# A change to a kernel

A Trainium2 kernel in raw Bass. Each change is traced through the code before it is run; then its result is given, and at the end why.

## The inputs

The reference program's inputs, by name, type and shape:

~~~text
x: float32 [50000, 128]
src: int32 [25000]
dst: int32 [25000]
L0_gnn_W1: float32 [128, 256]
L0_gnn_b1: float32 [256]
L0_gnn_W2: float32 [256, 128]
L0_gnn_b2: float32 [128]
L1_gnn_W_msg: float32 [128, 128]
L1_gnn_b_msg: float32 [128]
L1_gnn_W_att: float32 [256, 1]
L1_gnn_b_att: float32 [1]
L1_gnn_W_ih: float32 [384, 128]
L1_gnn_b_ih: float32 [384]
L1_gnn_W_hh: float32 [384, 128]
L1_gnn_b_hh: float32 [384]
L1_gnn_gamma: float32 [128]
L1_gnn_beta: float32 [128]
~~~

## The kernel

This version passes the check below. Parts that the changes do not touch are left out, as marked.

~~~python
from contextlib import ExitStack
import concourse.bass as bass
import numpy as np
from concourse import mybir
N = 50000
E = 25000
D = 128
P = 128
J = 4
GN = J * P
NG = -(-N // GN)
NP = NG * GN
NT = NG * J
TAIL = N - (NG - 1) * GN
U = 4
KEPT = 58
FREE = NG - KEPT
FIRST_COLS = 7 * J
PAIRS = 5
STEPPED = 2
OH_SLOTS = 2
ET = -(-E // P)
BATCHES = ET // (2 * PAIRS)
REST = ET // 2 - BATCHES * PAIRS
EP = ET * P
EL = EP + P
DM = D + 2
FAST_COLS = ((0, 128), (128, 192), (320, 192))
W = len(FAST_COLS)
WT = W * NG
WIDE = 2 * P
BACK = max(at % P for at, n in FAST_COLS)
LATE = NG - 4
GATES_OF_SLOT = [len(range(first, LATE + 2, 4)) for first in (4, 2)]
GATES = sum(GATES_OF_SLOT)
OWN_ROWS = NG - 2
AD_CHUNKS = [min(P, NT - at) for at in range(0, NT, P)]
NOWHERE = 1000.0
PAD_DST = 65535
SKIP = 1 << 20
SURE = 1e30
LN_EPS = 1e-5
BN_EPS = 1e-5
ALU = mybir.AluOpType
ACT = mybir.ActivationFunctionType
AX_X = mybir.AxisListType.X
# ... lines 47 to 51 left out
    def __init__(self, cols, wide, spans, parts, landings):
        self.cols = cols
        self.wide, self.spans, self.parts = wide, spans, parts
        self.landings = landings
    def gathered(self, n, g):
        per_group = 16 * self.landings
        return g.dma(4, self.landings) + per_group * n * groups_of_slot(g.slot(4), 4)
def tiles_of(at, n):
    return range(at // P, -(-(at + n) // P))
SLOW = Mode([(P * j, P) for j in range(J)], P, [(0, P)] * J, [[(j, 0)] for j in range(J)], 1)
FAST = Mode(FAST_COLS, WIDE, [(at - P * tiles_of(at, n)[0], P * len(tiles_of(at, n))) for at, n in FAST_COLS],
            [[(w, P * (j - tiles_of(at, n)[0])) for w, (at, n) in enumerate(FAST_COLS) if j in tiles_of(at, n)] for j in range(J)], W)
class Group:
    def __init__(self, i, c, kept=None, unroll=U):
        self.i, self.c, self.unroll = i, c, unroll
        self.index = i * unroll + c
        self.fixed = isinstance(i, int)
        self.kept = self.index >= FREE if self.fixed else kept
    def slot(self, k):
        return self.c % k
    def done(self):
        return self.i * self.unroll + (self.c + 1)
    def freed(self, k):
        return self.i * self.unroll + (self.c + 1 - k)
    def gate_early(self):
        return self.c % 2 == 0 and not (self.fixed and not 2 <= self.index < LATE + 2)
    def gate(self):
        return self.i * (self.unroll // 2) + self.c // 2
    def gate_slot(self):
        return self.c // 2 % 2
    def gate_dma(self):
        return 16 * (self.i * (self.unroll // 4) + (self.c // 2 - 1) // 2 + 1)
    def gate_dma_freed(self):
        return 16 * (self.i * (self.unroll // 4) + (self.c // 2 - 1) // 2)
    def pairs(self):
        return self.i * (self.unroll // 2) + (self.c + 1) // 2
    def dma(self, k, n=1):
        return self.i * (16 * n * (self.unroll // k)) + 16 * n * (self.c // k + 1)
    def dma_freed(self, k, n=1):
        return self.i * (16 * n * (self.unroll // k)) + 16 * n * (self.c // k)
class Turn(Group):
    def __init__(self, i, c):
        super().__init__(i, c, unroll=8)
        self.turn = self.index
        self.kept = self.turn >= 2 * FREE or c % 2 == 1 if self.fixed else c % 2 == 1
        if self.fixed and self.turn >= 2 * FREE:
            self.index = self.turn
        else:
            self.index = i * 4 + c // 2 + (FREE if self.kept else 0)
    def fetched(self):
        return Group(self.i, self.c // 2, unroll=4)
def groups_of_slot(u, k):
    return len(range(u, NG, k))
def wait_all_dmas(eng, slots, n=1, groups=NG):
    for u, sem in enumerate(slots):
        eng.wait_ge(sem, 16 * n * len(range(u, groups, len(slots))))
def wait(eng, sem, value):
    if isinstance(value, int) and value <= 0:
        return
    eng.wait_ge(sem, value)
def in_register(eng, value):
    return value if isinstance(value, int) else eng.to_reg(value)
def run_pass(eng, step, lag, kept_only=False, unroll=U):
    def at(i, u, kept=None):
        def group_of(stage_lag):
            g = Group(i, u - stage_lag, kept, unroll)
            return None if g.fixed and not (FREE if kept_only else 0) <= g.index < NG else g
        return group_of
    first, border, last = -(-(lag + unroll) // unroll), FREE // unroll, NG // unroll
    if not kept_only:
        for t in range(first * unroll):
            step(at(t // unroll, t % unroll))
        with eng.Fori(first, border) as i:
            for u in range(unroll):
                step(at(i, u, False))
# ... lines 127 to 131 left out
    for t in range(last * unroll, NG + lag):
        step(at(t // unroll, t % unroll))
def run_turns(eng, step, lag):
    def at(i, u):
        def turn_of(stage_lag):
            t = Turn(i, u - stage_lag) if not isinstance(i, int) else Turn(*divmod(i * 8 + u - stage_lag, 8))
            return None if t.fixed and not 0 <= t.turn < NG else t
        return turn_of
    first, last = -(-(lag + 8) // 8), 2 * FREE // 8
    for t in range(first * 8):
        step(at(t // 8, t % 8))
    with eng.Fori(first, last) as i:
        for u in range(8):
            step(at(i, u))
    for t in range(last * 8, NG + lag):
        step(at(t // 8, t % 8))
def build_gnn(nc, x, xT, src, dst, w1, b1, w2, b2, wmsg, bmsg, watt, batt, wih, bih, whh, bhh, gamma, beta, out):
    ctx = ExitStack()
    with ctx:
        def sb(name, shape, dt=F32):
            return ctx.enter_context(nc.sbuf_tensor(name, shape, dt))
        def sem(name):
            return ctx.enter_context(nc.semaphore(name))
        def sems(name, k):
            return [sem(f"{name}{u}") for u in range(k)]
        XP = nc.dram_tensor("XP", [NG, P, J * D], F32).ap()
        G2 = nc.dram_tensor("G2", [NG, P, J * D], F32).ap()
        MT = nc.dram_tensor("MT", [NG, P, J * DM], F32).ap()
        SUM = nc.dram_tensor("SUM", [NG, P, J * D], F32).ap()
        SUMM = nc.dram_tensor("SUMM", [NG, P, J * DM], F32).ap()
        OWN = nc.dram_tensor("OWN", [NG, P, J * D], F32).ap()
        YT = nc.dram_tensor("YT", [NG, P, GN], F32).ap()
        HT = nc.dram_tensor("HT", [FREE, P, GN], F32).ap()
        HN = nc.dram_tensor("HN", [FREE, P, GN], F32).ap()
        HR = nc.dram_tensor("HR", [NG, P, GN], F32).ap()
        AD = nc.dram_tensor("AD", [NG, J, P], F32).ap()
        DQ = nc.dram_tensor("DQ", [NG, J, P], F32).ap()
# ... lines 169 to 175 left out
        def group_of_table(table, g):
            return table[bass.ds(g.index, 1)].rearrange("a p n -> (a p) n")
        def row_of_group(table, g):
            return table[bass.ds(g.index, 1)].rearrange("a j p -> a (j p)").to_broadcast([P, GN])
        bank = [ctx.enter_context(nc.psum_tensor(f"bank{b}", [P, 512], F32)) for b in range(8)]
# ... lines 181 to 183 left out
        after = sb("after", [P, P])
# ... lines 185 to 200 left out
        ROWI = sb("ROWI", [P, WT], I32)
        LOC = sb("LOC", [P, J * NG])
        WD = sb("WD", [P, J * NG])
        DINV = sb("DINV", [P, NT])
        DSQ = sb("DSQ", [P, NT])
        slow_i = sb("slow_i", [P, 1], I32)
        def several(name, n, shape, dt=F32):
            return [sb(f"{name}{u}", shape, dt) for u in range(n)]
        e_src = sb("e_src", [P, ET], I32)
# ... lines 210 to 216 left out
        def two(name, shape, dt=F32):
            return [sb(f"{name}{u}", shape, dt) for u in range(2)]
        st6 = several("st6", 4, [P, J, 6])
        st_s = several("st_s", 4, [P, J])
        st_d = several("st_d", 4, [P, J])
        st_v = several("st_v", 4, [P, J])
        st_q = several("st_q", 4, [P, J])
        st_r = several("st_r", 4, [P, J])
        st_m = several("st_m", 4, [P, J])
        p_s = several("p_s", 4, [P, 2 * J])
        p_d = several("p_d", 4, [P, 2 * J])
        p_v = several("p_v", 4, [P, 2 * J])
        p_q = several("p_q", 4, [P, 2 * J])
        p_r = several("p_r", 4, [P, 2 * J])
        p_m = several("p_m", 4, [P, 2 * J])
        hsum = sb("hsum", [P, NG])
        hsq = sb("hsq", [P, NG])
        bn = sb("bn", [P, 8])
        gath = several("gath", 4, [P, J, DM])
        pst6 = [tile[:].rearrange("p j d -> p (j d)")[:, 0:2 * J * 6].rearrange("p (j s) -> p j s", s=6) for tile in gath]
        onehot = several("onehot", 2, [P, W * WIDE])
        zeros = gath[0][:].rearrange("p j d -> p (j d)")
        e_col, e_same, e_junk = (onehot[0][:, at * P:(at + 1) * P] for at in range(3))
        e_msg, e_tgt = (onehot[0][:, 3 * P + at * DM:3 * P + (at + 1) * DM] for at in range(2))
        e_sum, e_new = (onehot[1][:, at * DM:(at + 1) * DM] for at in range(2))
        keep = sb("keep", [P, KEPT * GN])
        def kept(g, at=0, n=GN):
            return keep[:, bass.ds((g.index - FREE) * GN + at, n)]
        spare = [tile[:].rearrange("p j d -> p (j d)") for tile in gath]
        spare_i = [rows.bitcast(I32) for rows in spare]
        dst_e, src_e = spare_i[0][:, 0:ET], spare_i[0][:, ET:2 * ET]
        hi_i, lo_i = spare_i[1][:, 0:ET], spare_i[1][:, ET:2 * ET]
        hi_f, lo_f = (rows.bitcast(F16)[:, 0:ET].rearrange("p (n b) -> p n b", b=2) for rows in (spare[2], spare[2][:, ET:]))
        deg = spare[3][:, 0:NT]
        win_one, win_q, win_run, win_deg = (tile[:, at:at + W * P].rearrange("p (w e) -> p w e", w=W)
                                            for tile in onehot for at in (0, W * P))
        first_steps = ExitStack()
        def early(name, shape, dt=F32):
            return first_steps.enter_context(nc.sbuf_tensor(name, shape, dt))
# ... lines 256 to 294 left out
        def names(*counts):
            left = iter(pages)
            return [[next(left)[:, 0:GN] for _ in range(n)] for n in counts]
# ... lines 298 to 303 left out
        AD_ALL = DSQ
# ... lines 305 to 307 left out
        o_t, y_late, o_h, y_soon, o_o = names(4, 4, 4, 4, 8)
# ... lines 309 to 334 left out
        a_st = sems("a_st", 4)
        a_oh, a_agg, a_xbs, a_own, a_trc, a_hid, a_relu, a_out, a_gs, a_rs = (
            sem("a_" + k) for k in "oh agg xb own trc hid relu out g r".split())
        a_xin, dq_st = sems("a_xin", 2), sem("dq_st")
        own_st = sems("own_st_in", 4)
        n_in, n_yst, n_mst = own_st, sems("n_yst", 4), sems("mst_ost", 8)
        n_oh, n_agg, n_zz, n_s6, n_sd, n_dq, n_var, n_root, n_rs, n_yy, n_tr, n_trc, n_mm, n_mc, n_adt, n_ad, n_hn, n_hk = (
            sem("n_" + k) for k in "oh agg zz s6 sd dq var root rs yy tr trc mm mc adt ad hn hk".split())
        h_st, ad_st = sems("h_st", 4), sem("ad_st")
        c_iny, c_ina, h_in = sems("c_iny", 4), sems("c_ina", 4), sems("h_in", 4)
        c_sgs, c_oh, c_agg, c_aT, c_pr, c_pz, c_pi, c_rs, c_zs, c_t1, c_t2, c_ns, c_ds, c_zd, c_hh, c_sqs = (
            sem("c_" + k) for k in "sg oh agg aT pr pz pi rs zs t1 t2 ns d zd hh sqs".split())
        n_gp, gr_copied, gr_moved = a_agg, a_gs, a_st[0:2]
        bn_v, bn_r, bn_ok = sem("bn_v"), sem("bn_r"), sem("bn_ok")
        o_iny, o_st = sems("o_iny", 4) + s_st[4:], n_mst
        o_q, o_tr, o_s6, o_sd, o_dq, o_var, o_root, o_rs, o_oo = (sem("o_" + k) for k in "q tr s6 sd dq var root rs oo".split())
        def rows_stored(k):
            return 16 * groups_of_slot(k, 4)
        W_LOADS = 15
        CONSTS = 15
        ROUND = 16 * FREE // 4
        def scaled_in(g):
            return s_all[g.slot(8) if g.kept else g.slot(4)]
        def scaled_st(g):
            return s_st[g.slot(8) if g.kept else g.slot(4)]
        def scaled_freed(g):
            first = FREE + (g.slot(8) - FREE) % 8
            return g.i * 16 - 16 * (first // 8) + (ROUND if g.slot(8) < 4 else 0) if g.kept else g.dma_freed(4)
        def scaled_stored(k):
            return 16 * len(range(FREE + (k - FREE) % 8, NG, 8))
        def wait_scaled_stored(eng):
            for k in range(8):
                eng.wait_ge(s_st[k], (ROUND if k < 4 else 0) + scaled_stored(k))
        def messages_stored(k):
            return 16 * len(range(k, NG, 8))
        def general_clear(sp, n, table, width, stored):
            flag = sp.value_load(slow_i[0:1, 0:1], min_val=0, max_val=1)
            with sp.If(flag > 0):
                stored()
                sp.wait_ge(gen["tables"], 2 + 4 * (n + 1))
                with sp.Fori(0, NG) as g:
                    sp.dma_start(table[bass.ds(g, 1)].rearrange("a p n -> (a p) n"), zeros[:, 0:J * width])\
                      .then_inc(gen["clear"], 16)
            stored()
# ... lines 379 to 400 left out
        def general_act(act, n):
            flag = act.value_load(slow_i[0:1, 0:1], min_val=0, max_val=1)
            with act.If(flag > 0):
                q = gen
                with act.Fori(0, ET) as t:
                    act.wait_ge(q["msg"], t + 1)
                    nc.scalar.activation(e_att[:, 1:2], e_att[:, 0:1], ACT.Sigmoid).then_inc(q["att"], 1)
        def general_tensor(pe, n, width, free=lambda: None):
            flag = pe.value_load(slow_i[0:1, 0:1], min_val=0, max_val=1)
            q = gen
            with pe.If(flag > 0):
                free()
                with pe.Fori(0, ET) as t:
                    pe.wait_ge(q["idx"], t + (n * ET + 1))
                    nc.tensor.transpose(bank[5][:, 0:P], e_col[:], ident[:]).then_inc(q["colT"], 1)
                    pe.wait_ge(q["same"], t + (n * ET + 1))
                    nc.tensor.matmul(bank[6][:, 0:width], e_same[:], e_msg[:, 0:width], start=True, stop=True).then_inc(q["prod"], 1)
# ... lines 418 to 459 left out
        def _(sp):
# ... lines 461 to 475 left out
            with sp.Fori(0, KEPT // 2) as i:
                for u in range(2):
                    sp.dma_start(keep[:, bass.ds(i * (2 * GN) + u * GN, GN)],
                                 x[bass.ds(i * 2 + (FREE + u), 1)].rearrange("a p n -> (a p) n")).then_inc(kept_in, 16)
            def scale(group_of):
                if (g := group_of(0)) and not g.kept:
                    k = g.slot(4)
                    if not (g.fixed and g.index < 4):
                        wait(sp, s_done, g.freed(4))
                        sp.dma_start(s_x[k], group_of_table(x, g)).then_inc(x_in[k], 16)
                if g := group_of(3):
                    done, half = in_register(sp, g.done()), in_register(sp, g.done() - FREE)
                    wait(sp, s_done, done)
                    if g.kept:
                        wait(sp, s_half, half)
                    sp.dma_start(group_of_table(XP, g), scaled_in(g)).then_inc(scaled_st(g), 16)
            run_pass(sp, scale, 3, unroll=8)
# ... lines 493 to 511 left out
            def conv_stored():
                wait_all_dmas(sp, a_st)
                wait_all_dmas(sp, own_st)
# ... lines 515 to 536 left out
            def gate_store(g):
                wait(sp, gr_copied, NG + g.gate())
                sp.dma_start(group_of_table(HR, g), n_gr[g.gate_slot()]).then_inc(gr_moved[g.gate_slot()], 16)
# ... lines 540 to 549 left out
            def stored():
                for k in range(2):
                    sp.wait_ge(gr_moved[k], rows_stored(k) + 16 * GATES_OF_SLOT[k])
                wait_all_dmas(sp, n_yst)
                wait_all_dmas(sp, n_mst)
                sp.wait_ge(ad_st, 32)
                wait_all_dmas(sp, h_st, 1, FREE)
# ... lines 557 to 562 left out
            def gru(group_of):
# ... lines 564 to 571 left out
                if g := group_of(2):
                    k = g.slot(4)
                    wait(sp, c_ds, g.freed(4))
                    wait(sp, c_pz, g.freed(4))
                    if not (g.fixed and g.index < 2):
                        sp.dma_start(c_y[k], group_of_table(YT, g)).then_inc(c_iny[k], 16)
                    if not g.kept:
                        wait(sp, c_t1, g.freed(4))
                        sp.dma_start(c_hn[k], group_of_table(HN, g)).then_inc(h_in[k], 16)
                if (g := group_of(7)) and not g.kept:
                    k = g.slot(4)
                    wait(sp, c_hh, g.done())
# ... lines 584 to 587 left out
            def final(turn_of):
                if g := turn_of(0):
                    k = g.slot(8)
                    if g.fixed and g.turn == 4:
                        sp.wait_ge(c_sgs, NG)
                    wait(sp, o_tr, g.freed(8))
                    if not g.kept:
                        sp.dma_start(o_h[k // 2], group_of_table(HT, g)).then_inc(h_in[k // 2], 16)
                    sp.dma_start(o_y[k], group_of_table(YT, g)).then_inc(o_iny[k], 16)
                if g := turn_of(14):
                    k = g.slot(8)
                    wait(sp, o_oo, g.done())
                    sp.dma_start(group_of_table(out, g), o_o[k]).then_inc(o_st[k], 16)
            run_turns(sp, final, 14)
            for k in range(8):
                sp.wait_ge(o_st[k], 2 * messages_stored(k))
        @block.gpsimd
        def _(pool):
            exact = dict(allow_small_or_imprecise_dtypes=True)
            nc.gpsimd.iota(col_h[:], [[1, NT], [0, 2]], base=0, channel_multiplier=0, **exact).then_inc(consts, 1)
            nc.gpsimd.iota(col_s[:], [[1, NT + 1]], base=-1, channel_multiplier=0, **exact).then_inc(consts, 1)
# ... lines 609 to 662 left out
            def scaled_rows_stored():
                wait_scaled_stored(pool)
            def conv_rows_stored():
                wait_all_dmas(pool, a_st)
                pool.wait_ge(a_agg, NG)
            def norm_rows_stored():
                wait_all_dmas(pool, n_yst)
                wait_all_dmas(pool, n_mst)
                pool.wait_ge(n_agg, NG)
# ... lines 672 to 689 left out
        def _(act):
# ... lines 691 to 703 left out
            act.wait_ge(dinv_ready, 1)
            def scale(group_of):
                if g := group_of(0):
                    if g.fixed and g.index == 1:
# ... lines 708 to 746 left out
            def norm(group_of):
# ... lines 748 to 750 left out
                if g := group_of(2):
                    k = g.slot(4)
                    wait(act, n_var, g.done())
                    nc.scalar.activation(st_q[k][:], st_v[k][:], ACT.Sqrt, bias=eps_sb[:, 0:1], scale=1.0 / D).then_inc(n_root, 1)
                if (g := group_of(3)) and not (g.fixed and g.index >= OWN_ROWS):
                    k = g.slot(4)
# ... lines 757 to 768 left out
            def hidden(g):
                k = g.slot(4)
                wait(act, n_hn, g.done())
                if not g.kept:
                    wait(act, h_st[k], g.dma_freed(4))
                nc.scalar.activation(kept(g) if g.kept else n_h[k], bank[6 + g.gate_slot()][:], ACT.Copy).then_inc(n_hk, 1)
                if g.gate_early() and not (g.fixed and g.index >= LATE):
                    reset_gate(g)
            def reset_gate(g):
                k = g.gate_slot()
                wait(act, n_gp, NG + g.gate())
                wait(act, gr_moved[k], rows_stored(k) + g.gate_dma_freed())
                nc.scalar.activation(n_gr[k], bank[7 - k][:], ACT.Copy).then_inc(gr_copied, 1)
# ... lines 782 to 797 left out
            def gru(group_of, mode):
                if g := group_of(4):
                    k = g.slot(2)
                    wait(act, c_pz, g.done())
                    wait(act, c_zd, g.freed(2))
                    nc.scalar.activation(c_z[k], bank_z[k][:], ACT.Sigmoid, bias=brz_sb[:, 1:2]).then_inc(c_zs, 1)
                if g := group_of(4):
                    k = g.slot(2)
                    wait(act, c_t2, g.done())
                    nc.scalar.activation(c_t[k], c_t[k], ACT.Tanh, bias=bih_sb[:, 2:3]).then_inc(c_ns, 1)
                if g := group_of(2):
                    k = g.slot(2)
# ... lines 810 to 812 left out
                if g := group_of(3):
                    k = g.slot(2)
                    wait(act, c_pr, g.done())
                    wait(act, c_hh, g.freed(2))
                    nc.scalar.activation(c_r[k], bank_r[k][:], ACT.Sigmoid, bias=brz_sb[:, 0:1]).then_inc(c_rs, 1)
                if g := group_of(0):
                    k = g.slot(4)
# ... lines 820 to 839 left out
            def batch_root():
                nc.scalar.activation(p_q[0][:, 0:1], eps_sb[:, 0:1], ACT.Sqrt)
                act.wait_ge(bn_v, 1)
                nc.scalar.activation(bn[:, 3:4], bn[:, 2:3], ACT.Sqrt, bias=eps_sb[:, 1:2]).then_inc(bn_r, 1)
            with act.If(flag < 1):
                run_pass(act, lambda group_of: gru(group_of, FAST), 5)
                batch_root()
            with act.If(flag > 0):
                run_pass(act, lambda group_of: gru(group_of, SLOW), 5)
                batch_root()
            act.wait_ge(c_hh, NG)
            wait_all_dmas(act, h_st, 2, FREE)
            def final(turn_of):
                if (g := turn_of(3)) and g.c % 2:
                    k = g.slot(8) // 2
                    wait(act, o_var, g.pairs())
                    nc.scalar.activation(p_q[k][:], p_v[k][:], ACT.Sqrt, bias=eps_sb[:, 0:1], scale=1.0 / D).then_inc(o_root, 1)
                if g := turn_of(6):
                    k = g.slot(8)
                    wait(act, o_rs, Group(g.i, g.c // 2 * 2 + 1, unroll=8).pairs())
                    wait(act, o_st[k], g.dma_freed(8) + messages_stored(k))
                    for j in range(J):
                        m = g.slot(2) * J + j
                        last = nc.scalar.activation(o_o[k][:, j * D:(j + 1) * D], bank[k][:, j * D:(j + 1) * D], ACT.Identity,
                                                    bias=p_m[k // 2][:, m:m + 1], scale=p_r[k // 2][:, m:m + 1])
                    last.then_inc(o_oo, 1)
            run_turns(act, final, 6)
        @block.vector
        def _(dve):
            count = [0]
            def link(ins):
                count[0] += 1
                ins.then_inc(dchain, 1)
                dve.wait_ge(dchain, count[0])
            nc.vector.memset(batt_sb[:, 1:2], 0.0)
            nc.vector.memset(eps_sb[:, 0:1], LN_EPS)
# ... lines 876 to 883 left out
            def one_hots(n):
                slot, at = n % OH_SLOTS, n * PAIRS
                pairs, tested = (PAIRS, PAIRS - STEPPED) if n < BATCHES else (REST, REST)
                wait(dve, oh_used, n + 1 - OH_SLOTS)
                def one_hot_pairs(made, parts, width, pairs):
                    return nc.vector.tensor_tensor(made[:, slot, 0:pairs], col_h[:, 0:width, :].unsqueeze(1).to_broadcast([P, pairs, width, 2]),
                                                   parts[:, at:at + pairs, :].unsqueeze(2).to_broadcast([P, pairs, width, 2]), ALU.is_equal)
                one_hot_pairs(oh_lo, lo_f, P, pairs)
                one_hot_pairs(oh_hi, hi_f, NT, tested).then_inc(oh_ready, 1)
# ... lines 893 to 912 left out
            def degrees(at, end):
                link(nc.vector.tensor_copy(t_b[:, at:end], bank[2][:, at:end]))
                link(nc.vector.scalar_tensor_tensor(t_a[:, at:end], bank[2][:, at + 1:end + 1], 2.0, t_b[:, at:end], ALU.add, ALU.subtract))
                nc.vector.scalar_tensor_tensor(deg[:, at:end], t_a[:, at:end], 0.5, bank[0][:, at:end], ALU.mult, ALU.add).then_inc(deg_plus, 1)
            def inverse_roots(n, at, end):
                dve.wait_ge(deg_plus, n)
                dve.wait_ge(rooted, n)
                link(nc.vector.reciprocal(DINV[:, at:end], root[:, at:end]))
                link(nc.vector.tensor_tensor(t_a[:, at:end], DINV[:, at:end], DINV[:, at:end], ALU.mult))
                link(nc.vector.tensor_tensor(t_b[:, at:end], t_a[:, at:end], deg[:, at:end], ALU.mult))
                link(nc.vector.tensor_scalar(t_a[:, at:end], t_b[:, at:end], -0.5, 1.5, ALU.mult, ALU.add))
                nc.vector.tensor_tensor(DINV[:, at:end], DINV[:, at:end], t_a[:, at:end], ALU.mult).then_inc(dinv_ready, 1)
# ... lines 925 to 931 left out
            def table_row(to, of, tmp):
                link(nc.vector.tensor_scalar(to, of, P - 1, 2, ALU.bitwise_and, ALU.logical_shift_left))
                link(nc.vector.tensor_scalar(tmp, of, 7, J - 1, ALU.logical_shift_right, ALU.bitwise_and))
                link(nc.vector.tensor_tensor(to, to, tmp, ALU.bitwise_or))
                link(nc.vector.tensor_scalar(tmp, of, 9, 9, ALU.logical_shift_right, ALU.logical_shift_left))
                link(nc.vector.tensor_tensor(to, to, tmp, ALU.bitwise_or))
            def per_window(col):
                return col[q].unsqueeze(2).to_broadcast([NG, W, P])
            def in_one_row(t, first, last):
                return t[q].rearrange("p w e -> p (w e)")[:, first:last]
# ... lines 942 to 981 left out
            nc.vector.memset(e_att[:], 0.0).then_inc(ready, 1)
            def scale(group_of):
                if g := group_of(0):
                    if g.fixed and g.index == FREE:
                        wait(dve, s_done, FREE)
                    wait(dve, scaled_st(g), scaled_freed(g))
                    for j in range(3):
                        last = nc.vector.tensor_scalar(scaled_in(g)[:, j * D:(j + 1) * D], kept(g, j * D, D),
                                                       DINV[:, bass.ds(g.index * J + j, 1)], None, ALU.mult)
                    last.then_inc(s_half, 1)
# ... lines 992 to 1014 left out
            def by_tile(rows):
                return rows.rearrange("p (j d) -> p j d", j=J)
            def both_ways(step, lag, unroll=U):
                flag = dve.value_load(slow_i[0:1, 0:1], min_val=0, max_val=1)
                with dve.If(flag < 1):
                    run_pass(dve, lambda group_of: step(group_of, FAST), lag, unroll=unroll)
                with dve.If(flag > 0):
                    run_pass(dve, lambda group_of: step(group_of, SLOW), lag, unroll=unroll)
            def column(table, g, w):
                return table[:, bass.ds(g.index + w * NG, 1)]
            def conv(group_of, mode):
                if g := group_of(2):
# ... lines 1027 to 1029 left out
                    wait(dve, a_hid, g.freed(2))
                    nc.vector.tensor_tensor(a_T[k], bank[k][:], a_t[k], ALU.add).then_inc(a_trc, 1)
                if g := group_of(0):
                    wait(dve, a_agg, g.freed(2))
# ... lines 1034 to 1037 left out
                if g := group_of(1):
                    k = g.slot(2)
                    wait(dve, a_xin[k], g.dma(2, 2))
                    wait(dve, a_trc, g.freed(2))
                    nc.vector.tensor_tensor(a_t[k], a_xt[k], a_dq[k], ALU.mult).then_inc(a_own, 1)
                if g := group_of(5):
# ... lines 1044 to 1101 left out
            def row_stats(g, rows_of, s6, used):
                k = g.slot(4)
                wait(dve, used, g.freed(4))
                for j in range(J):
                    last = nc.vector.bn_stats(st6[k][:, j, :], rows_of(j))
                last.then_inc(s6, 1)
# ... lines 1108 to 1172 left out
            def batch_map():
# ... lines 1174 to 1181 left out
                dve.wait_ge(bn_r, 1)
                link(nc.vector.reciprocal(bn[:, 4:5], bn[:, 3:4]))
                link(nc.vector.tensor_tensor(bn[:, 5:6], gb_sb[:, 0:1], bn[:, 4:5], ALU.mult))
                link(nc.vector.tensor_tensor(bn[:, 7:8], bn[:, 5:6], bn[:, 0:1], ALU.mult))
# ... lines 1186 to 1189 left out
                run_pass(dve, lambda group_of: gru(group_of, FAST), 4)
                batch_map()
            count[0] = chained
            with dve.If(flag > 0):
                run_pass(dve, lambda group_of: gru(group_of, SLOW), 4)
                batch_map()
            wait_all_dmas(dve, h_st, 2, FREE)
            def final(turn_of):
                if g := turn_of(2):
                    k = g.slot(4)
                    wait(dve, o_tr, g.done())
                    wait(dve, o_var, Group(g.i, g.c // 2 * 2 - 7, unroll=8).pairs())
                    for j in range(J):
                        last = nc.vector.bn_stats(pst6[g.slot(8) // 2][:, g.slot(2) * J + j, :], bank[g.slot(8)][:, j * D:(j + 1) * D])
                    last.then_inc(o_s6, 1)
                e = turn_of(5)
                if e and e.c % 2 == 0:
                    e = None
                if (g := turn_of(2)) and g.c % 2 == 0:
                    g = None
                if e:
                    k = e.slot(8) // 2
                    wait(dve, o_root, e.pairs())
                    nc.vector.reciprocal(p_r[k][:], p_q[k][:]).then_inc(o_dq, 1)
                if g:
                    k = g.slot(8) // 2
                    wait(dve, o_s6, g.done())
                    wait(dve, o_oo, g.freed(8))
                    part = [pst6[k][:, :, n:n + 1].rearrange("p j a -> p (j a)") for n in range(6)]
                    nc.vector.tensor_tensor(p_d[k][:], part[1], part[4], ALU.subtract).then_inc(o_sd, 1)
                    nc.vector.tensor_tensor(p_s[k][:], part[1], part[4], ALU.add)
                    nc.vector.tensor_tensor(p_v[k][:], part[2], part[5], ALU.add)
                    wait(dve, o_sd, g.i * 8 + (g.c // 2 * 2 + 1))
                    nc.vector.tensor_tensor(p_d[k][:], p_d[k][:], p_d[k][:], ALU.mult).then_inc(o_sd, 1)
                if e:
                    k = e.slot(8) // 2
                    wait(dve, o_dq, e.pairs())
                    nc.vector.scalar_tensor_tensor(p_m[k][:], p_s[k][:], -0.5, p_r[k][:], ALU.mult, ALU.mult).then_inc(o_rs, 1)
                if g:
                    k = g.slot(8) // 2
                    wait(dve, o_sd, g.i * 8 + (g.c // 2 * 2 + 2))
                    nc.vector.scalar_tensor_tensor(p_v[k][:], p_d[k][:], D / 4.0, p_v[k][:], ALU.mult, ALU.add).then_inc(o_var, 1)
            run_turns(dve, final, 5)
        @block.tensor
        def _(pe):
            pe.wait_ge(coarse, 1)
            pe.wait_ge(consts, CONSTS)
            for w in range(W):
                last = nc.tensor.matmul(bank[1][0:NG, w:w + 1], ended[:, w, :], ones[:, 0:1], start=True, stop=True)
            last.then_inc(coarse, 1)
            for n in range(BATCHES + 1):
                slot = n % OH_SLOTS
                pairs, tested = (PAIRS, PAIRS - STEPPED) if n < BATCHES else (REST, REST)
                pe.wait_ge(oh_ready, n + 2)
                for b in range(tested):
                    for c in range(2):
                        last = nc.tensor.matmul(bank[0][:, 0:NT], oh_lo[:, slot, b, :, c], oh_hi[:, slot, b, :, c],
                                                start=n == 0 and b + c == 0, stop=n == BATCHES and b == pairs - 1 and c == 1,
                                                skip_group_check=True)
                if tested < pairs:
                    pe.wait_ge(steps_ready, n + 1)
                for b in range(tested, pairs):
                    for c in range(2):
                        last = nc.tensor.matmul(bank[2][:, 0:NT + 1], oh_lo[:, slot, b, :, c], step_hi[:, slot, 2 * (b - tested) + c, 0:NT + 1],
                                                start=n == 0 and b == tested and c == 0, stop=n == BATCHES - 1 and b == pairs - 1 and c == 1,
                                                skip_group_check=True)
                last.then_inc(oh_used, 1)
# ... lines 1257 to 1282 left out
            def busy(n, b, width):
                for _ in range(n):
                    nc.tensor.matmul(bank[b][:, 0:width], ident[:], whh_sb[:, 0:width], start=True, stop=True)
            def both_ways(step, lag, unroll=U, begin=lambda: None, end=lambda: None):
                flag = pe.value_load(slow_i[0:1, 0:1], min_val=0, max_val=1)
                with pe.If(flag < 1):
                    begin()
                    run_pass(pe, lambda group_of: step(group_of, FAST), lag, unroll=unroll)
                    end()
                with pe.If(flag > 0):
                    run_pass(pe, lambda group_of: step(group_of, SLOW), lag, unroll=unroll)
                    end()
            def conv(group_of, mode):
                if g := group_of(1):
                    k = g.slot(2)
                    wait(pe, a_trc, g.freed(2))
                    wait(pe, a_oh, g.done())
                    wait(pe, landed[g.slot(4)], mode.gathered(0, g))
# ... lines 1301 to 1306 left out
                if g := group_of(2):
                    k = g.slot(2)
                    wait(pe, a_trc, g.done())
                    wait(pe, a_relu, g.freed(2))
                    for h in range(2):
# ... lines 1312 to 1322 left out
            def conv_begin():
                pe.wait_ge(s_half, KEPT)
                wait_scaled_stored(pe)
                busy(8, 7, 3 * D)
# ... lines 1327 to 1329 left out
            def recurrent(g):
                if g.c % 2:
                    wait(pe, n_hk, g.freed(1))
                else:
                    wait(pe, gr_copied, NG + min(g.gate() - 1, GATES) if g.fixed else NG + g.gate() - 1)
                nc.tensor.matmul(bank[6 + g.gate_slot()][:], whh_sb[:, 2 * D:3 * D], n_T[g.slot(4)], start=True, stop=True).then_inc(n_hn, 1)
                if g.gate_early() and not (g.fixed and g.index >= LATE):
                    reset_gate(g)
            def reset_gate(g):
                wait(pe, n_hk, g.freed(1))
                nc.tensor.matmul(bank[7 - g.gate_slot()][:], whh_sb[:, 0:D], n_T[g.slot(4)], start=True, stop=True).then_inc(n_gp, 1)
# ... lines 1341 to 1361 left out
            def transposes(g):
                k = g.slot(2)
                wait(pe, n_yy, g.done())
                wait(pe, n_trc, g.freed(2))
                for j in range(J):
                    last = nc.tensor.transpose(bank[2 + k][:, j * P:(j + 1) * P], n_m[g.slot(8)][:, j * DM:j * DM + D], ident[:])
                last.then_inc(n_tr, 1)
            def products(g):
                y = n_T[g.slot(4)]
                wait(pe, n_trc, g.done())
                if not (g.fixed and g.index >= LATE):
                    recurrent(g)
                wait(pe, n_mc, g.freed(2))
                for j in range(J):
                    last = nc.tensor.matmul(bank[4 + g.slot(2)][:, 2 * j:2 * j + 2], y[:, j * P:(j + 1) * P], watt_sb[:], start=True, stop=True)
                last.then_inc(n_mm, 1)
            def norm_end():
                late = [Group(index // 8, index % 8, unroll=8) for index in range(LATE, NG)]
                pe.wait_ge(n_trc, NG)
                recurrent(late[0])
                pe.wait_ge(n_mc, NG)
                for q, rows in enumerate(AD_CHUNKS):
                    last = nc.tensor.transpose(bank[3][0:rows, q * P:(q + 1) * P], AD_ALL[:, q * P:q * P + rows], ident[:])
                last.then_inc(n_adt, 1)
                reset_gate(late[0])
                for g in late[1:]:
                    recurrent(g)
            both_ways(norm, 6, unroll=8, end=norm_end)
            general_tensor(pe, 2, DM, lambda: pe.wait_ge(n_hk, NG))
            def gru(group_of, mode):
# ... lines 1392 to 1400 left out
                if g := group_of(3):
# ... lines 1402 to 1415 left out
                    wait(pe, c_zs, g.freed(2))
                    if not early_part:
                        nc.tensor.matmul(bank_z[k][:], whh_sb[:, D:2 * D], y, start=True, stop=False)
                    nc.tensor.matmul(bank_z[k][:], wc_sb[:, D:2 * D], a, start=False, stop=True).then_inc(c_pz, 1)
                if g := group_of(1):
# ... lines 1421 to 1424 left out
                    for w, (at, n) in enumerate(mode.cols):
                        last = nc.tensor.matmul(bank[k][:, at:at + n], gath[g.slot(4)][:, w, 0:D], onehot[k][:, at:at + n],
                                                start=True, stop=True)
                    last.then_inc(c_agg, 1)
                    if g.fixed and g.index == 0:
                        busy(4, 7, 3 * D)
            both_ways(gru, 3)
            for gates in (c_aT, c_rs, c_t1, c_t2, c_zs):
                pe.wait_ge(gates, NG)
            busy(4, 7, 3 * D)
            def final(turn_of):
                if g := turn_of(1):
                    k = g.slot(8)
                    out_bank = bank[k]
                    wait(pe, o_iny[k], g.dma(8) + (scaled_stored(k) if k >= 4 else 0))
                    wait(pe, o_oo, g.freed(8))
                    for part in (o_y[k], o_t[g.slot(4)]):
                        if part is o_t[g.slot(4)]:
                            wait(pe, o_q, g.done())
                        for j in range(J):
                            tile = slice(j * P, (j + 1) * P)
                            last = nc.tensor.matmul(out_bank[:, tile], part[:, tile], ident[:], is_transpose=True,
                                                    start=part is o_y[k] and j == 0, stop=part is o_t[g.slot(4)] and j == J - 1,
                                                    skip_group_check=True)
                    last.then_inc(o_tr, 1)
            run_turns(pe, final, 1)
_INS = ["x", "xT", "src", "dst", "W1", "b1", "W2", "b2", "W_msg", "b_msg", "W_att", "b_att", "W_ih", "b_ih", "W_hh", "b_hh", "gamma", "beta"]
def kernel(**inputs):
# ... lines 1453 to 1461 left out
    def columns(v):
        return np.ascontiguousarray(v.reshape(-1, P).T)
# ... lines 1464 to 1471 left out
    args = [nc.dram_tensor(f"in_{k}", arrays[k].shape, mybir.dt.from_np(arrays[k].dtype), kind="ExternalInput").ap() for k in _INS]
    result = nc.dram_tensor("out_y", [NG, P, J * D], F32, kind="ExternalOutput").ap()
# ... lines 1474 to 1478 left out
~~~

## The check

Each version is built for the chip and then run in the instruction-level simulator with its race detector on. The run must end, and the outputs must be finite and agree with the reference within bounds. A version can fail by a data race, a semaphore race, a deadlock, NaN or inf, wrong values, a read of memory that it has not written, or a refusal by the build. The simulator fills memory that was never written with NaN and refuses most reads of bytes that still belong to an earlier tile. The race detector takes semaphore waits and drains, with what follows from them, as order. Queue order serves between TensorE's matmuls and transposes, except in the row-tile case below; on another engine it does not order a compute instruction's write after an earlier compute instruction's read, whatever the distance. It also counts as data races, when nothing orders them, two engines on one PSUM bank and 32-partition quadrant, reads included; two matmuls from different row tiles of one tiling mode into one bank and quadrant; and two Pool instructions in which different Q7 cores both read or both write the same 16 partitions, the cores being counted from each operand's start partition. A wait on an engine's compute instruction covers its earlier compute instructions. Most reads of SBUF or PSUM bytes last written under another tensor's name are refused, padding included.

## Change 1, to the kernel above

~~~diff
--- before.py
+++ after.py
@@ -100,6 +100,22 @@
             self.index = i * 4 + c // 2 + (FREE if self.kept else 0)
     def fetched(self):
         return Group(self.i, self.c // 2, unroll=4)
+    def quads(self):
+        return self.i * 2 + (self.c // 4 + 1)
+    def quads_freed(self):
+        return self.i * 2 + (self.c // 4 - 1)
+    def half(self):
+        return self.c // 4 % 2
+    def closes(self):
+        return self.c % 4 == 3 or self.fixed and self.turn == NG - 1
+    def by_dve(self):
+        return self.c % 8 == 7
+    def written_by_dve(self):
+        return self.i + (self.c // 8 + 1)
+    def written_by_act(self):
+        return self.i * 7 + (self.c // 8 * 7 + self.c % 8 + 1)
+    def before(self):
+        return Turn(self.i, self.c - 8)
 def groups_of_slot(u, k):
     return len(range(u, NG, k))
 def wait_all_dmas(eng, slots, n=1, groups=NG):
@@ -223,17 +239,17 @@
         st_q = several("st_q", 4, [P, J])
         st_r = several("st_r", 4, [P, J])
         st_m = several("st_m", 4, [P, J])
-        p_s = several("p_s", 4, [P, 2 * J])
-        p_d = several("p_d", 4, [P, 2 * J])
-        p_v = several("p_v", 4, [P, 2 * J])
-        p_q = several("p_q", 4, [P, 2 * J])
-        p_r = several("p_r", 4, [P, 2 * J])
-        p_m = several("p_m", 4, [P, 2 * J])
+        p_s = several("p_s", 2, [P, 4 * J])
+        p_d = several("p_d", 2, [P, 4 * J])
+        p_v = several("p_v", 2, [P, 4 * J])
+        p_q = several("p_q", 2, [P, 4 * J])
+        p_r = several("p_r", 2, [P, 4 * J])
+        p_m = several("p_m", 2, [P, 4 * J])
         hsum = sb("hsum", [P, NG])
         hsq = sb("hsq", [P, NG])
         bn = sb("bn", [P, 8])
         gath = several("gath", 4, [P, J, DM])
-        pst6 = [tile[:].rearrange("p j d -> p (j d)")[:, 0:2 * J * 6].rearrange("p (j s) -> p j s", s=6) for tile in gath]
+        pst6 = [tile[:].rearrange("p j d -> p (j d)")[:, 0:4 * J * 6].rearrange("p (j s) -> p j s", s=6) for tile in gath[0:2]]
         onehot = several("onehot", 2, [P, W * WIDE])
         zeros = gath[0][:].rearrange("p j d -> p (j d)")
         e_col, e_same, e_junk = (onehot[0][:, at * P:(at + 1) * P] for at in range(3))
@@ -346,6 +362,7 @@
             sem("c_" + k) for k in "sg oh agg aT pr pz pi rs zs t1 t2 ns d zd hh sqs".split())
         n_gp, gr_copied, gr_moved = a_agg, a_gs, a_st[0:2]
         bn_v, bn_r, bn_ok = sem("bn_v"), sem("bn_r"), sem("bn_ok")
+        o_dve = a_trc
         o_iny, o_st = sems("o_iny", 4) + s_st[4:], n_mst
         o_q, o_tr, o_s6, o_sd, o_dq, o_var, o_root, o_rs, o_oo = (sem("o_" + k) for k in "q tr s6 sd dq var root rs oo".split())
         def rows_stored(k):
@@ -365,6 +382,14 @@
         def wait_scaled_stored(eng):
             for k in range(8):
                 eng.wait_ge(s_st[k], (ROUND if k < 4 else 0) + scaled_stored(k))
+        def wait_written(eng, g):
+            if g.by_dve():
+                wait(eng, o_dve, g.written_by_dve() + NG)
+            else:
+                wait(eng, o_oo, g.written_by_act())
+        def wait_bank_written(eng, g):
+            if not (g.fixed and g.turn < 8):
+                wait_written(eng, g.before())
         def messages_stored(k):
             return 16 * len(range(k, NG, 8))
         def general_clear(sp, n, table, width, stored):
@@ -596,7 +621,7 @@
                     sp.dma_start(o_y[k], group_of_table(YT, g)).then_inc(o_iny[k], 16)
                 if g := turn_of(14):
                     k = g.slot(8)
-                    wait(sp, o_oo, g.done())
+                    wait_written(sp, g)
                     sp.dma_start(group_of_table(out, g), o_o[k]).then_inc(o_st[k], 16)
             run_turns(sp, final, 14)
             for k in range(8):
@@ -850,20 +875,20 @@
             act.wait_ge(c_hh, NG)
             wait_all_dmas(act, h_st, 2, FREE)
             def final(turn_of):
-                if (g := turn_of(3)) and g.c % 2:
-                    k = g.slot(8) // 2
-                    wait(act, o_var, g.pairs())
+                if (g := turn_of(0)) and g.closes():
+                    k = g.half()
+                    wait(act, o_var, g.quads())
                     nc.scalar.activation(p_q[k][:], p_v[k][:], ACT.Sqrt, bias=eps_sb[:, 0:1], scale=1.0 / D).then_inc(o_root, 1)
-                if g := turn_of(6):
+                if (g := turn_of(4)) and not g.by_dve():
                     k = g.slot(8)
-                    wait(act, o_rs, Group(g.i, g.c // 2 * 2 + 1, unroll=8).pairs())
+                    wait(act, o_rs, g.quads())
                     wait(act, o_st[k], g.dma_freed(8) + messages_stored(k))
                     for j in range(J):
-                        m = g.slot(2) * J + j
+                        m = g.slot(4) * J + j
                         last = nc.scalar.activation(o_o[k][:, j * D:(j + 1) * D], bank[k][:, j * D:(j + 1) * D], ACT.Identity,
-                                                    bias=p_m[k // 2][:, m:m + 1], scale=p_r[k // 2][:, m:m + 1])
+                                                    bias=p_m[k // 4][:, m:m + 1], scale=p_r[k // 4][:, m:m + 1])
                     last.then_inc(o_oo, 1)
-            run_turns(act, final, 6)
+            run_turns(act, final, 4)
         @block.vector
         def _(dve):
             count = [0]
@@ -1196,40 +1221,38 @@
             wait_all_dmas(dve, h_st, 2, FREE)
             def final(turn_of):
                 if g := turn_of(2):
-                    k = g.slot(4)
                     wait(dve, o_tr, g.done())
-                    wait(dve, o_var, Group(g.i, g.c // 2 * 2 - 7, unroll=8).pairs())
+                    wait(dve, o_var, g.quads_freed())
                     for j in range(J):
-                        last = nc.vector.bn_stats(pst6[g.slot(8) // 2][:, g.slot(2) * J + j, :], bank[g.slot(8)][:, j * D:(j + 1) * D])
+                        last = nc.vector.bn_stats(pst6[g.half()][:, g.slot(4) * J + j, :], bank[g.slot(8)][:, j * D:(j + 1) * D])
                     last.then_inc(o_s6, 1)
-                e = turn_of(5)
-                if e and e.c % 2 == 0:
-                    e = None
-                if (g := turn_of(2)) and g.c % 2 == 0:
-                    g = None
-                if e:
-                    k = e.slot(8) // 2
-                    wait(dve, o_root, e.pairs())
-                    nc.vector.reciprocal(p_r[k][:], p_q[k][:]).then_inc(o_dq, 1)
-                if g:
-                    k = g.slot(8) // 2
-                    wait(dve, o_s6, g.done())
-                    wait(dve, o_oo, g.freed(8))
+                if (m := turn_of(3)) and m.closes():
+                    k = m.half()
+                    wait(dve, o_s6, m.done())
+                    wait_bank_written(dve, Turn(m.i, m.c // 4 * 4 + 3 - k))
                     part = [pst6[k][:, :, n:n + 1].rearrange("p j a -> p (j a)") for n in range(6)]
                     nc.vector.tensor_tensor(p_d[k][:], part[1], part[4], ALU.subtract).then_inc(o_sd, 1)
                     nc.vector.tensor_tensor(p_s[k][:], part[1], part[4], ALU.add)
                     nc.vector.tensor_tensor(p_v[k][:], part[2], part[5], ALU.add)
-                    wait(dve, o_sd, g.i * 8 + (g.c // 2 * 2 + 1))
+                    wait(dve, o_sd, m.i * 4 + (m.c // 4 * 2 + 1))
                     nc.vector.tensor_tensor(p_d[k][:], p_d[k][:], p_d[k][:], ALU.mult).then_inc(o_sd, 1)
-                if e:
-                    k = e.slot(8) // 2
-                    wait(dve, o_dq, e.pairs())
+                    wait(dve, o_sd, m.i * 4 + (m.c // 4 * 2 + 2))
+                    nc.vector.scalar_tensor_tensor(p_v[k][:], p_d[k][:], D / 4.0, p_v[k][:], ALU.mult, ALU.add).then_inc(o_var, 1)
+                if (e := turn_of(4)) and e.closes():
+                    k = e.half()
+                    wait(dve, o_root, e.quads())
+                    nc.vector.reciprocal(p_r[k][:], p_q[k][:]).then_inc(o_dq, 1)
+                    wait(dve, o_dq, e.quads())
                     nc.vector.scalar_tensor_tensor(p_m[k][:], p_s[k][:], -0.5, p_r[k][:], ALU.mult, ALU.mult).then_inc(o_rs, 1)
-                if g:
-                    k = g.slot(8) // 2
-                    wait(dve, o_sd, g.i * 8 + (g.c // 2 * 2 + 2))
-                    nc.vector.scalar_tensor_tensor(p_v[k][:], p_d[k][:], D / 4.0, p_v[k][:], ALU.mult, ALU.add).then_inc(o_var, 1)
-            run_turns(dve, final, 5)
+                    if e.by_dve():
+                        wait(dve, o_rs, e.quads())
+                        wait(dve, o_st[7], e.dma_freed(8) + messages_stored(7))
+                        for j in range(J):
+                            n = e.slot(4) * J + j
+                            last = nc.vector.tensor_scalar(o_o[7][:, j * D:(j + 1) * D], bank[7][:, j * D:(j + 1) * D],
+                                                           p_r[k][:, n:n + 1], p_m[k][:, n:n + 1], ALU.mult, ALU.add)
+                        last.then_inc(o_dve, 1)
+            run_turns(dve, final, 4)
         @block.tensor
         def _(pe):
             pe.wait_ge(coarse, 1)
@@ -1437,7 +1460,7 @@
                     k = g.slot(8)
                     out_bank = bank[k]
                     wait(pe, o_iny[k], g.dma(8) + (scaled_stored(k) if k >= 4 else 0))
-                    wait(pe, o_oo, g.freed(8))
+                    wait_bank_written(pe, g)
                     for part in (o_y[k], o_t[g.slot(4)]):
                         if part is o_t[g.slot(4)]:
                             wait(pe, o_q, g.done())
~~~

### Trace

1. Hunks, in order.
 - `Turn` gains quads, quads_freed, half, closes, by_dve, written_by_dve, written_by_act and before.
 - p_s, p_d, p_v, p_q, p_r and p_m become two tiles of [P,16] instead of four of [P,8]; pst6 becomes 96 columns of gath[0] and gath[1].
 - `o_dve = a_trc`; helpers wait_written and wait_bank_written are added.
 - SP's output store waits through wait_written.
 - ACT: Sqrt at lag 0 once per quad, output at lag 4 except for turns with c%8==7.
 - DVE: stats at lag 2, variance at lag 3, reciprocal and p_m at lag 4, plus the output of slot 7 from bank[7] into o_o[7].
 - PE: the bank reuse wait is replaced.

2. Counts. NG=98, FREE=40. Turns 3, 7, ..., 95 close 24 quads, and turn 97 (i=12, c=1) closes the 25th through `self.turn == NG - 1`. quads() of turns 96 and 97 is 24+0+1=25. written_by_act: turn 0 gives 1, turn 6 gives 7, turn 8 gives 8, turn 97 gives 84+0+1+1=86, and 98-12=86. written_by_dve: turn 7 gives 1, turn 95 gives 12. With negative c, SP at lag 14 meets c=-9: turn 8i-9 has count i-1, and the formula gives i+(-2+1). These agree.

3. Do the o_sd values fit? Each quad increments twice. Turn 3 waits for 1 then 2, turn 7 for 3 then 4. In the loop c=-1 gives 4i-1; quads before 2i-1 supplied 4i-2, so the first increment meets it. Turn 97 waits for 49 after 48. Exact.

4. Can the alias on a_trc be met by wrong increments? The printed increment is `nc.vector.tensor_tensor(a_T[k], ...).then_inc(a_trc, 1)`, one per group and so 98, from DVE. The new ones are also from DVE and later in its stream. Conv waits are at most 98; the new waits are 99 and above. Conv is partly left out, and no printed line adds another user. Closed by the `+ NG`.

5. PSUM reuse on PE. Turn 15 writes bank 7: before() is turn 7, wait a_trc ≥ 99, which covers the DVE output and the earlier bn_stats of bank 7. Turn 8 writes bank 0: o_oo ≥ 1, ACT's output of turn 0, itself behind o_rs ≥ 1 and therefore behind DVE's stats. Turn 97 waits for turn 89: 77+1+1=79, right. ACT never reads bank 7 here, so ACT and DVE do not meet on it. ACT reads banks 0 to 6 only after o_rs of that quad, when that quad's stats are complete.

6. pst6 reuse on DVE, where queue order does not order a write after a read. Turn 8 writes pst6[0]: `wait(dve, o_var, g.quads_freed())` gives 0+2+(0-1)=1, quad 0's variance, later than all reads of pst6[0]. Turn 4 gives 0 and goes into pst6[1], unused so far. The last gru readers of gath[0] and gath[1] are PE matmuls, before PE's o_tr, which DVE waits on. 96 columns fit within 4·130=520.

7. Are p tiles overwritten while still read? Quad 2 (turn 11, k=0): `Turn(m.i, m.c // 4 * 4 + 3 - k)` is turn 11, before is turn 3, o_oo ≥ 4, the last ACT output of quad 0. That lies behind o_rs ≥ 1, so p_s was read for p_m, and ACT's reads of p_r and p_m are done. Quad 3 (k=1): turn 14, before is 6, o_oo ≥ 7, the last ACT turn of quad 1. DVE's own output of turn 7 also reads p_r[1] and p_m[1]. Before e=15 writes them, DVE has waited o_tr ≥ 16, PE's turn 15 was behind a_trc ≥ 99, and that closes the same-engine case as well. Turn 97: turn 99 minus 8 is 91, value 84-7+4=81, and turn 91 is 77+4=81.

8. p_q and p_v. ACT's Sqrt of quad q waits o_var ≥ q+1, and DVE's reciprocal of quad q-2 is earlier in DVE's stream, so the overwrite of p_q is ordered. p_v of quad q follows the o_root wait of quad q-2 at DVE step 4q-1.

9. Read after write within DVE. The Trainium skill (VectorE, "The DRAIN you can't avoid") says the drain does not make a same-engine read after write safe. Here p_d is behind the first o_sd wait. p_v and the squared p_d are behind the second, which covers the earlier unmarked adds. p_r is behind o_dq, p_m behind o_rs. All have waits.

10. Does the short last quad read unwritten bytes? Turns 96 and 97 fill J columns 0..7 of pst6[0]; columns 8..15 still hold quad 22. They were written, are finite, and their p_m columns are read by no output.

11. Deadlock? ACT step 4q+3 blocks for variance q, after output of turns up to 4q-2. DVE makes it in step 4q+6, needing stats of turn 4q+4, thus PE's bank from turn 4q-4: output done. Its wait_bank_written reaches at most 4q-5, done too. A bank from a slot-7 turn, such as turn 15's, needs DVE's step 11, before stats at step 17. ACT's output of turn 4q waits o_rs at DVE step 4q+7, where stats of 4q+5 need turn 4q-3, output at ACT step 4q+1. No cycle.

12. Stores: output g+8 needs SP's store of g at step g+14. The load ahead waits o_tr ≥ g+7, whose last transpose needs turn g-2 written. DVE's slot 7 output also needs only an earlier store, of turn e-8. Final steps: ACT step 97 waits o_var ≥ 25; DVE step 99 needs o_root ≥ 24 from ACT step 95 and the store of 87, all available; step 100 gives 25. Then o_rs 25 releases 96 and 97 at ACT steps 100 and 101. Pool's final part is left out, so whether it waits on o_oo cannot be settled here.

13. o_o[7] now has a DVE writer. Its page may have served the gru phase. DVE has waited o_root from ACT, which is after ACT's `act.wait_ge(c_hh, NG)` and its earlier work, o_tr from PE after PE's gru work, and all h_st. The message stores counted on `o_st[7]` and the previous output store close with `wait(dve, o_st[7], e.dma_freed(8) + messages_stored(7))`: turn 7 waits 192, turn 15 waits 208.

14. Is the new instruction legal and equal in value? One PSUM tensor input, two fp32 [P,1] scalars, an fp32 SBUF output. x·p_r+p_m matches ACT's Identity with scale and bias. Column index e.slot(4)·J+j is 12..15 for c=7. Sizes of p tiles sum to the same 192 columns.

15. Weighing: no fault was found. The riskiest access is DVE's rewrite of p_r[1] and p_m[1] after its own slot-7 read; `wait_bank_written(pe, g)` followed by `wait(dve, o_tr, g.done())` closes it. What remains is the unseen Pool final and left-out uses of a_trc. The forecast is that the version passes.

Verdict before the run: it passes the check (chance of passing: 87 in 100).

### Result

The version passed the check. It also gave the right result on a Trainium2 chip.

## Why change 1 passed

A near version failed with a data race:

~~~text
PsumBankConflict: PSUM bank conflict (core 0): PE WRITE(bank7) and the earlier DVE READ(bank7) both use PSUM bank 7, partitions 0-31, and nothing orders them: the earlier instruction is DVE instruction #3907 and engine PE is only synchronized with DVE instructions through #3903.
[cut]
~~~

From that version to this one (the hunks that bear on the fault; 2 others are left out):

~~~diff
--- before.py
+++ after.py
@@ -105,12 +105,16 @@
     def quads_freed(self):
         return self.i * 2 + (self.c // 4 - 1)
+    def half(self):
+        return self.c // 4 % 2
     def closes(self):
         return self.c % 4 == 3 or self.fixed and self.turn == NG - 1
     def by_dve(self):
-        return self.c == 7
-    def written(self):
-        return self.i * 7 + (self.c + 1)
-    def written_before(self):
-        return (self.i - 1) * 7 + (self.c + 1)
+        return self.c % 8 == 7
+    def written_by_dve(self):
+        return self.i + (self.c // 8 + 1)
+    def written_by_act(self):
+        return self.i * 7 + (self.c // 8 * 7 + self.c % 8 + 1)
+    def before(self):
+        return Turn(self.i, self.c - 8)
 def groups_of_slot(u, k):
     return len(range(u, NG, k))
@@ -381,14 +385,10 @@
         def wait_written(eng, g):
             if g.by_dve():
-                wait(eng, o_dve, g.i + (NG + 1))
+                wait(eng, o_dve, g.written_by_dve() + NG)
             else:
-                wait(eng, o_oo, g.written())
+                wait(eng, o_oo, g.written_by_act())
         def wait_bank_written(eng, g):
-            if g.fixed and g.i == 0:
-                return
-            if g.by_dve():
-                wait(eng, o_dve, g.i + NG)
-            else:
-                wait(eng, o_oo, g.written_before())
+            if not (g.fixed and g.turn < 8):
+                wait_written(eng, g.before())
         def messages_stored(k):
             return 16 * len(range(k, NG, 8))
~~~

The easiest place to break is PE's rewrite of bank 7. DVE, not ACT, now reads that bank last. `run_turns(pe, final, 1)` handles turn 15 inside the loop, as i=2, c=-1. Here `self.c % 8 == 7` is true for -1, and `before()` gives c=-9. `written_by_dve()` is then 2+(-2+1)=1, so PE waits for a_trc ≥ 99, the increment on DVE's last output instruction of turn 7.

The near version tested `self.c == 7`. For c=-1 that is false, so PE waited for o_oo ≥ (2-1)*7+0=7, ACT's output of turn 6. That output is behind o_rs ≥ 2, DVE's p_m instruction, and says nothing of the four `tensor_scalar` reads that follow it. The message fits: DVE #3907 is four past #3903, the last one PE was synchronized with. The pair is likely turn 15's transpose against turn 7's fourth read, since the message names no turn.

The deciding rule is in the message: two engines on one PSUM bank and quadrant need an order. The Trainium skill (PSUM) says the hardware does not arbitrate such a collision but raises an error; the near version on a chip is not run.

The trace in hindsight. The forecast was right. Steps 2 and 5 decided it: step 2 carried the count to c=-9, and step 5 took turn 15 to a_trc ≥ 99, covering both the DVE output and the bn_stats of bank 7. Recounted: 25 quads, 12 DVE outputs, 86 ACT outputs, 79 for turn 97, 81 for turn 91, and 192 and 208 on `o_st[7]`. Step 4 on other users of a_trc, step 12 on Pool's final part and step 13 on o_o[7]'s page rested in part on left-out lines; the pass settles them for the simulator, and the chip run gave the right result.

To carry over. When every eighth item of a lagged, unrolled loop moves to another engine, evaluate the slot test and each wait count at negative c (here -1 and -9), and check that the bank's next writer waits on the engine that now reads it last.
